# Reworked start-up of a gated tanh-recurrence kernel: gate biases moved off the TensorEngine, gate PSUM laid out per output half, loads and warm-up reordered, input scaling run one block further ahead

A Trainium2 kernel in raw Bass, reviewed for correctness before it was run.

## The reference

~~~python
import numpy as np
import jax
import jax.numpy as jnp
def _softmax(x, axis=-1):
    return jax.nn.softmax(x, axis=axis)
def _gelu(x):
    return jax.nn.gelu(x, approximate=True)
def _silu(x):
    return jax.nn.silu(x)
def _sigmoid(x):
    return jax.nn.sigmoid(x)
def _layernorm(x, axis=-1, eps=1e-05):
    m = jnp.mean(x, axis=axis, keepdims=True)
    v = jnp.var(x, axis=axis, keepdims=True)
    return (x - m) / jnp.sqrt(v + eps)
def _scatter_add(tgt, idx, src, axis=0):
    return tgt.at[idx].add(src)
def _segment_sum(src, seg, n):
    return jax.ops.segment_sum(src, seg, n)
kernel_name = 'mk_cond_resid_d2_seqx_r4_b7c9f4'
def setup_inputs(seed: int=0):
    np.random.seed(seed)
    _w = jnp.asarray
    def _rec_inputs():
        import jax
        import jax.numpy as jnp
        _rk = jax.random.key(seed)
        x = -0.000125 + 0.9999 * jax.random.normal(jax.random.fold_in(_rk, 1), (32, 256, 256), jnp.float32)
        _lenS = 256 - jax.random.randint(jax.random.fold_in(_rk, 7), (32,), 0, max(1, 256 // 4) + 1, jnp.int32)
        _lenS2 = 256 - jax.random.randint(jax.random.fold_in(_rk, 8), (32,), 0, max(1, 256 // 4) + 1, jnp.int32)
        cond_1024 = 0.00782532 + 1.00527 * jax.random.normal(jax.random.fold_in(_rk, 11), (32, 256), jnp.float32)
        return (x, cond_1024)
    x, cond_1024 = _rec_inputs()
    def _L0_cond_setup():
        import jax, jax.numpy as jnp
        import numpy as np
        INV_SQRT2 = 0.7071067811865476
        key = jax.random.key(seed)
        k1, k2, k3, k4 = jax.random.split(key, 4)
        B, N, d = (8, 1024, 256)
        scale = 1.0 / np.sqrt(d)
        return {'v': jax.random.normal(k1, (B, N, d), dtype=jnp.float32), 'q_pool': jax.random.normal(k2, (B, d), dtype=jnp.float32), 'W1': jax.random.normal(k3, (d, d), dtype=jnp.float32) * scale, 'b1': jnp.zeros((d,), dtype=jnp.float32), 'W2': jax.random.normal(k4, (d, d), dtype=jnp.float32) * scale, 'b2': jnp.zeros((d,), dtype=jnp.float32)}
    _L0_cond_all = _L0_cond_setup()
    _L0_cond_in = {k: v for k, v in _L0_cond_all.items() if k in ('W1', 'b1', 'W2', 'b2')}
    del _L0_cond_all
    def _L1_cond_setup():
        import jax, jax.numpy as jnp
        import numpy as np
        N, T, D, H = (64, 128, 256, 256)
        key = jax.random.key(seed)
        k1, k2, k3, k4 = jax.random.split(key, 4)
        x = jax.random.normal(k1, (N, T, D), dtype=jnp.float32)
        h0 = jax.random.normal(k2, (N, H), dtype=jnp.float32)
        Wx = jax.random.normal(k3, (D, H), dtype=jnp.float32) / np.sqrt(D)
        Wh = jax.random.normal(k4, (H, H), dtype=jnp.float32) / np.sqrt(H)
        b = jnp.zeros((H,), dtype=jnp.float32)
        return {'x': x, 'h0': h0, 'Wx': Wx, 'Wh': Wh, 'b': b}
    _L1_cond_all = _L1_cond_setup()
    _L1_cond_in = {k: v for k, v in _L1_cond_all.items() if k in ('Wx', 'Wh', 'b')}
    del _L1_cond_all
    return {'x': x, 'cond_1024': cond_1024, 'L0_cond_W1': _L0_cond_in['W1'], 'L0_cond_b1': _L0_cond_in['b1'], 'L0_cond_W2': _L0_cond_in['W2'], 'L0_cond_b2': _L0_cond_in['b2'], 'L1_cond_Wx': _L1_cond_in['Wx'], 'L1_cond_Wh': _L1_cond_in['Wh'], 'L1_cond_b': _L1_cond_in['b']}
def reference(x, cond_1024, L0_cond_W1, L0_cond_b1, L0_cond_W2, L0_cond_b2, L1_cond_Wx, L1_cond_Wh, L1_cond_b):
    import jax
    import jax.numpy as jnp
    def _L0_cond_ref(v, q_pool, W1, b1, W2, b2):
        import jax, jax.numpy as jnp
        import numpy as np
        INV_SQRT2 = 0.7071067811865476
        B, N, d = v.shape
        h = jax.nn.silu(q_pool @ W1.T + b1)
        gate = jax.nn.sigmoid(h @ W2.T + b2)[:, None, :]
        levels = int(np.log2(N))
        a = v
        details = []
        for _ in range(levels):
            e, o = (a[:, 0::2], a[:, 1::2])
            details.append((e - o) * INV_SQRT2)
            a = (e + o) * INV_SQRT2
        a = a * gate
        for dc in reversed(details):
            dc = dc * gate
            e = (a + dc) * INV_SQRT2
            o = (a - dc) * INV_SQRT2
            n = e.shape[1]
            a = jnp.stack([e, o], axis=2).reshape(B, 2 * n, d)
        return v + a
    def _L1_cond_ref(x, h0, Wx, Wh, b):
        import jax, jax.numpy as jnp
        import numpy as np
        N, T, D, H = (64, 128, 256, 256)
        xW = jnp.einsum('ntd,dh->nth', x, Wx) + b
        xW_t = jnp.swapaxes(xW, 0, 1)
        def step(prev_h, xw):
            next_h = jnp.tanh(prev_h @ Wh + xw)
            return (next_h, next_h)
        _, h_t = jax.lax.scan(step, h0, xW_t)
        return jnp.swapaxes(h_t, 0, 1)
    x = x + _L0_cond_ref(x, cond_1024, L0_cond_W1, L0_cond_b1, L0_cond_W2, L0_cond_b2)
    x = x + _L1_cond_ref(x, cond_1024, L1_cond_Wx, L1_cond_Wh, L1_cond_b)
    return x
_drawn_inputs = setup_inputs
def setup_inputs(seed=0):
    import zlib
    import numpy as np
    out = dict(_drawn_inputs(seed))
    spreads = {'L0_cond_b1': (0.0, 0.8), 'L0_cond_b2': (0.0, 0.8), 'L1_cond_b': (0.0, 0.475)}
    factors = {}
    for name, (base, spread) in spreads.items():
        noise = np.random.default_rng([zlib.crc32(name.encode()), seed]).standard_normal(out[name].shape)
        drawn = base * np.exp(spread * noise) if base else spread * noise
        out[name] = jnp.asarray(drawn.astype(out[name].dtype))
    for name, factor in factors.items():
        out[name] = (out[name] * factor).astype(out[name].dtype)
    return out
~~~

## The kernel before

This version passed the check below.

~~~python
from contextlib import ExitStack
import concourse.bass as bass
from concourse import mybir
F32 = mybir.dt.float32
BF16 = mybir.dt.bfloat16
F16 = mybir.dt.float16
ALU = mybir.AluOpType
ACT = mybir.ActivationFunctionType
P = 128
DMA = 16
F16_MAX = 65504.0
def build(nc, x, w1_cond, w2, wx, wh, rows, out):
    CHUNKS, HALVES, N = x.shape[1:]
    D = HALVES * P
    B = w1_cond.shape[2] - D
    CS = N // B
    T = CHUNKS * CS
    assert (B, D, T, CS) == (32, 256, 256, 16)
    BLOCKS = [(0, 0), (0, 1), (1, 1), (1, 0)]
    SPLIT = 3 * P
    with ExitStack() as ctx:
        def sb(name, shape, dt=F32):
            return ctx.enter_context(nc.sbuf_tensor(name, shape, dt))
        def sem(name):
            return ctx.enter_context(nc.semaphore(name))
        w1_t = sb("w1_t", [P, HALVES, D + B])
        w2_t = sb("w2_t", [P, HALVES, D])
        wx_sb = sb("wx_sb", [P, HALVES, D])
        wh_sb = sb("wh_sb", [P, HALVES * D])
        gate_b = sb("gate_b", [1, 2, D])
        factors = sb("factors", [1, 2, B])
        ones = sb("ones", [P, 256], BF16)
        wh_a = sb("wh_a", [P, SPLIT], F16)
        wh_b = sb("wh_b", [P, SPLIT], BF16)
        wh_c = sb("wh_c", [P, SPLIT], BF16)
        wh_rest = sb("wh_rest", [P, SPLIT])
        b_parts = sb("b_parts", [P, D])
        tanh_z = sb("tanh_z", [P, HALVES, B])
        silu2 = sb("silu2", [P, HALVES, B])
        g_t = sb("g_t", [P, HALVES, B])
        x1 = sb("x1", [P, CHUNKS, HALVES, N])
        h_t = sb("h_t", [P, CHUNKS, HALVES, N])
        h1 = sb("h1", [P, 2, HALVES, B], F16)
        h2 = sb("h2", [P, 2, HALVES, B], F16)
        bank = [[[ctx.enter_context(nc.psum_tensor(f"bank_{s}{e}{m}", [P, 512], F32)) for m in range(HALVES)]
                 for e in range(2)] for s in range(2)]
        pre = [[[b[:, 0:N // 2].rearrange("p (s b) -> p s b", b=B) for b in parity] for parity in slot]
               for slot in bank]
        z_ps = [bank[1][0][layer][:, 256:256 + HALVES * B].rearrange("p (m b) -> p m b", b=B) for layer in range(2)]
        rows_loaded = sem("rows_loaded")
        b_loaded = sem("b_loaded")
        w1_loaded = sem("w1_loaded")
        w2_loaded = sem("w2_loaded")
        wx_loaded = sem("wx_loaded")
        wh_loaded = sem("wh_loaded")
        x_first_loaded = sem("x_first_loaded")
        x_loaded = [sem(f"x_loaded_{c}") for c in range(CHUNKS)]
        ones_ready = sem("ones_ready")
        factors_ready = sem("factors_ready")
        b_cleared = sem("b_cleared")
        b_ready = sem("b_ready")
        wh_a_ready = sem("wh_a_ready")
        wh_rest_ready = sem("wh_rest_ready")
        wh_b_ready = sem("wh_b_ready")
        wh_c_ready = sem("wh_c_ready")
        z1_product = sem("z1_product")
        z2_product = sem("z2_product")
        tanh_z1_ready = sem("tanh_z1_ready")
        tanh_z2_ready = sem("tanh_z2_ready")
        silu_ready = sem("silu_ready")
        g_ready = sem("g_ready")
        x1_ready = sem("x1_ready")
        pre_ready = [sem(f"pre_ready_{m}") for m in range(HALVES)]
        h1_ready = [sem(f"h1_ready_{m}") for m in range(HALVES)]
        h_ready = [sem(f"h_ready_{m}") for m in range(HALVES)]
        h2_ready = [sem(f"h2_ready_{m}") for m in range(HALVES)]
        out_ready = sem("out_ready")
        out_stored = sem("out_stored")
        STORES = [(c, 0, CS, (c + 1) * CS // 2) for c in range(CHUNKS - 1)]
        STORES += [(CHUNKS - 1, 0, 8, T // 2 - 4), (CHUNKS - 1, 8, 4, T // 2 - 2), (CHUNKS - 1, 12, 2, T // 2 - 1),
                   (CHUNKS - 1, 14, 2, T // 2 + 1)]
        FIRST = N // 2
        BIAS_AT = {7: (0, 0), 8: (0, 1), 11: (1, 0), 12: (1, 1)}
        def high_half(tile):
            return tile.bitcast(BF16).rearrange("p (n two) -> p n two", two=2)[:, :, 1]
        block = ctx.enter_context(nc.Block())
        @block.sync
        def _(sp):
            sp.dma_start(w1_t[:], w1_cond).then_inc(w1_loaded, DMA)
            sp.dma_start(w2_t[:], w2).then_inc(w2_loaded, DMA)
            sp.dma_start(wx_sb[:], wx).then_inc(wx_loaded, DMA)
            sp.dma_start(x1[:, 0, :, 0:FIRST], x[:, 0, :, 0:FIRST]).then_inc(x_first_loaded, DMA)
            sp.dma_start(x1[:, 0, :, FIRST:N], x[:, 0, :, FIRST:N]).then_inc(x_loaded[0], DMA)
            sp.wait_ge(wh_loaded, DMA)
            sp.wait_ge(x_first_loaded, DMA)
            for c in range(1, CHUNKS):
                sp.dma_start(x1[:, c, :, :], x[:, c, :, :]).then_inc(x_loaded[c], DMA)
            for c, first, steps, count in STORES:
                sp.wait_ge(out_ready, count)
                cols = slice(first * B, (first + steps) * B)
                sp.dma_start(out[:, c, :, cols], h_t[:, c, :, cols]).then_inc(out_stored, DMA)
            sp.wait_ge(out_stored, DMA * len(STORES))
        @block.gpsimd
        def _(pool):
            nc.gpsimd.memset(b_parts[:], 0.0).then_inc(b_cleared, 1)
        @block.scalar
        def _(act):
            act.dma_start(gate_b[:], rows[:, 0:2, :]).then_inc(rows_loaded, DMA)
            act.dma_start(wh_sb[:], wh).then_inc(wh_loaded, DMA)
            act.wait_ge(b_cleared, 1)
            act.dma_start(b_parts[32:97:32, :], rows[0, 2:5, :]).then_inc(b_loaded, DMA)
            act.wait_ge(z1_product, 1)
            nc.scalar.activation(tanh_z[:], z_ps[0], ACT.Tanh, scale=0.5).then_inc(tanh_z1_ready, 1)
            act.wait_ge(wh_rest_ready, 1)
            nc.scalar.copy(wh_b[:], high_half(wh_rest[:])).then_inc(wh_b_ready, 1)
            act.wait_ge(z2_product, 1)
            nc.scalar.activation(tanh_z[:], z_ps[1], ACT.Tanh, scale=0.25).then_inc(tanh_z2_ready, 1)
            for t in range(T):
                c, s = t // CS, t % CS
                z_t = [pre[c % 2][s % 2][m][:, s // 2, :] for m in range(HALVES)]
                cols = slice(s * B, (s + 1) * B)
                act.wait_ge(pre_ready[0], t + 1)
                if t < T - 1:
                    nc.scalar.activation(h1[:, t % 2, 0, :], z_t[0], ACT.Tanh).then_inc(h1_ready[0], 1)
                nc.scalar.activation(h_t[:, c, 0, cols], z_t[0], ACT.Tanh).then_inc(h_ready[0], 1)
                act.wait_ge(pre_ready[1], t + 1)
                nc.scalar.activation(h_t[:, c, 1, cols], z_t[1], ACT.Tanh).then_inc(h_ready[1], 1)
                if t < T - 1:
                    nc.scalar.activation(h1[:, t % 2, 1, :], z_t[1], ACT.Tanh).then_inc(h1_ready[1], 1)
        @block.tensor
        def _(pe):
            def warm_up(n, into):
                for _ in range(n):
                    nc.tensor.matmul(into[:, 256:512], ones[:, 0:P], ones[:], start=True, stop=True)
            def gate_bias(layer):
                for m in range(HALVES):
                    nc.tensor.matmul(z_ps[layer][:, m, :], gate_b[:, layer, m * P:(m + 1) * P], factors[:, layer, :],
                                     start=(m == 0), stop=False, skip_group_check=True)
            def gate_layer(layer, w_t, operand, product):
                for k in range(HALVES):
                    for m in range(HALVES):
                        done = nc.tensor.matmul(z_ps[layer][:, m, :], w_t[:, k, m * P:(m + 1) * P], operand[:, k, :],
                                                start=False, stop=(k == HALVES - 1), skip_group_check=True)
                done.then_inc(product, 1)
            def lay_bias(c, e, m, opens=True):
                nc.tensor.matmul(pre[c % 2][e][m], high_half(b_parts[:, m * P:(m + 1) * P]), ones[:],
                                 start=opens, stop=False, skip_group_check=True)
            def lay_input(i):
                c, part = i // 16, i // 8 % 2
                e, k, m = (i % 2, i // 4 % 2, i // 2 % 2) if part else (i // 4 % 2, i // 2 % 2, i % 2)
                steps = slice(part * CS // 4, (part + 1) * CS // 4)
                moving = x1[:, c, k, :].rearrange("p (s e b) -> p s e b", e=2, b=B)[:, steps, e, :]
                return nc.tensor.matmul(pre[c % 2][e][m][:, steps, :], wx_sb[:, k, m * P:(m + 1) * P], moving,
                                        start=False, stop=False, skip_group_check=True)
            def recur(t, k, m, weights, h_part, start=False, stop=False):
                s, at = t % CS, BLOCKS.index((k, m)) * P
                return nc.tensor.matmul(pre[t // CS % 2][s % 2][m][:, s // 2, :], weights[:, at:at + P],
                                        h_part, start=start, stop=stop, skip_group_check=True)
            pe.wait_ge(ones_ready, 1)
            warm_up(11, bank[1][1][0])
            pe.wait_ge(factors_ready, 2)
            pe.wait_ge(rows_loaded, DMA)
            gate_bias(0)
            gate_bias(1)
            pe.wait_ge(w1_loaded, DMA)
            gate_layer(0, w1_t, w1_t[:, :, D:], z1_product)
            warm_up(3, bank[1][1][0])
            pe.wait_ge(w2_loaded, DMA)
            pe.wait_ge(silu_ready, 1)
            gate_layer(1, w2_t, silu2, z2_product)
            pe.wait_ge(wh_loaded, DMA)
            for m in range(HALVES):
                for k in range(HALVES):
                    recur(0, k, m, wh_sb, w1_t[:, k, D:], start=(k == 0))
            pe.wait_ge(b_ready, 2)
            lay_bias(0, 0, 0, opens=False)
            lay_bias(0, 0, 1, opens=False)
            lay_bias(0, 1, 0)
            lay_bias(0, 1, 1)
            pe.wait_ge(wx_loaded, DMA)
            for m in range(HALVES):
                for k in range(HALVES):
                    pe.wait_ge(x1_ready, k + 1)
                    done = lay_input(2 * k + m)
                done.then_inc(pre_ready[m], 1)
            def fill(t):
                if t == 0:
                    for i in range(4, 8):
                        pe.wait_ge(x1_ready, i // 2 + 1)
                        lay_input(i)
                elif t + 7 < CHUNKS * CS:
                    i = t + 7
                    pe.wait_ge(x1_ready, (i // 4 * 2 + i % 2 if i // 8 % 2 else i // 2) + 1)
                    lay_input(i)
                c, s = t // CS + 1, t % CS
                if c < CHUNKS and s in BIAS_AT:
                    lay_bias(c, *BIAS_AT[s])
                if t >= T - 7:
                    warm_up(2, bank[0][0][0])
            for t in range(T):
                if t > 0:
                    h1_last, h2_last = h1[:, (t - 1) % 2, :, :], h2[:, (t - 1) % 2, :, :]
                    h_last = h_t[:, (t - 1) // CS, 1, (t - 1) % CS * B:((t - 1) % CS + 1) * B]
                    pe.wait_ge(h1_ready[0], t)
                    if t == 1:
                        pe.wait_ge(wh_a_ready, 1)
                        pe.wait_ge(wh_b_ready, 1)
                        pe.wait_ge(wh_c_ready, 1)
                    for m in range(HALVES):
                        for weights in (wh_a, wh_b, wh_c):
                            recur(t, 0, m, weights, h1_last[:, 0, :])
                    pe.wait_ge(h_ready[1], t)
                    recur(t, 1, 0, wh_sb, h_last)
                    pe.wait_ge(h2_ready[0], t)
                    recur(t, 0, 0, wh_a, h2_last[:, 0, :], stop=True).then_inc(pre_ready[0], 1)
                    recur(t, 0, 1, wh_a, h2_last[:, 0, :])
                    pe.wait_ge(h1_ready[1], t)
                    for weights in (wh_a, wh_b, wh_c):
                        recur(t, 1, 1, weights, h1_last[:, 1, :])
                    pe.wait_ge(h2_ready[1], t)
                    recur(t, 1, 1, wh_a, h2_last[:, 1, :], stop=True).then_inc(pre_ready[1], 1)
                fill(t)
        @block.vector
        def _(dve):
            def scale(p):
                c, part = p // 8, p // 4 % 2
                e, k = (p % 2, p // 2 % 2) if part else (p // 2 % 2, p % 2)
                if p == 0:
                    dve.wait_ge(x_first_loaded, DMA)
                if p % 8 == (0 if c else 4):
                    dve.wait_ge(x_loaded[c], DMA)
                steps = slice(part * CS // 4, (part + 1) * CS // 4)
                cols = x1[:, c, k, :].rearrange("p (s e b) -> p s e b", e=2, b=B)[:, steps, e, :]
                nc.vector.tensor_tensor(cols, cols, g_t[:, k, :].unsqueeze(1).to_broadcast([P, CS // 4, B]), ALU.mult)\
                    .then_inc(x1_ready, 1)
            def add_out(t, halves=slice(0, HALVES)):
                c, cols = t // CS, slice(t % CS * B, (t % CS + 2) * B)
                nc.vector.tensor_tensor(h_t[:, c, halves, cols], h_t[:, c, halves, cols], x1[:, c, halves, cols],
                                        ALU.add).then_inc(out_ready, 1)
            nc.vector.memset(ones[:], 1.0).then_inc(ones_ready, 1)
            nc.vector.memset(factors[:, 0, :], 1.0).then_inc(factors_ready, 1)
            nc.vector.memset(factors[:, 1, :], 2.0).then_inc(factors_ready, 1)
            dve.wait_ge(b_loaded, DMA)
            nc.vector.tensor_tensor(b_parts[64:97, :], b_parts[64:97, :], high_half(b_parts[64:97, :]), ALU.subtract)\
                .then_inc(b_ready, 1)
            dve.wait_ge(b_ready, 1)
            nc.vector.tensor_tensor(b_parts[96:97, :], b_parts[96:97, :], high_half(b_parts[96:97, :]), ALU.subtract)\
                .then_inc(b_ready, 1)
            dve.wait_ge(wh_loaded, DMA)
            nc.vector.tensor_scalar(wh_a[:], wh_sb[:, 0:SPLIT], F16_MAX, -F16_MAX, ALU.min, ALU.max)\
                .then_inc(wh_a_ready, 1)
            dve.wait_ge(tanh_z1_ready, 1)
            nc.vector.scalar_tensor_tensor(out=silu2[:], in0=tanh_z[:], scalar=1.0, in1=z_ps[0],
                                           op0=ALU.add, op1=ALU.mult).then_inc(silu_ready, 1)
            dve.wait_ge(wh_a_ready, 1)
            nc.vector.tensor_tensor(wh_rest[:], wh_sb[:, 0:SPLIT], wh_a[:], ALU.subtract).then_inc(wh_rest_ready, 1)
            dve.wait_ge(wh_rest_ready, 1)
            nc.vector.tensor_tensor(wh_c[:], wh_rest[:], high_half(wh_rest[:]), ALU.subtract).then_inc(wh_c_ready, 1)
            dve.wait_ge(tanh_z2_ready, 1)
            nc.vector.tensor_scalar(g_t[:], tanh_z[:], 0.5, 2.5, ALU.mult, ALU.add).then_inc(g_ready, 1)
            dve.wait_ge(g_ready, 1)
            for p in range(4):
                scale(p)
            for t in range(T):
                c, s = t // CS, t % CS
                cols = slice(s * B, (s + 1) * B)
                for m in range(HALVES if t < T - 1 else 0):
                    dve.wait_ge(h1_ready[1] if m else h_ready[0], t + 1)
                    nc.vector.tensor_tensor(h2[:, t % 2, m, :], h_t[:, c, m, cols], h1[:, t % 2, m, :],
                                            ALU.subtract).then_inc(h2_ready[m], 1)
                if t == 0:
                    scale(4)
                elif t % 2 == 1 and (t + 9) // 2 < 8 * CHUNKS:
                    scale((t + 9) // 2)
                elif t % 2 == 0:
                    add_out(t - 2)
            for m in range(HALVES):
                dve.wait_ge(h2_ready[m], T - 1)
                dve.wait_ge(h_ready[m], T)
                add_out(T - 2, halves=slice(m, m + 1))
def kernel(**inputs):
    import numpy as np
    import concourse.bacc as bacc
    from concourse.bass_utils import run_bass_kernel_spmd
    def halves_apart(a):
        return np.asarray(a).reshape(2, P, -1).transpose(1, 0, 2)
    steps, features = inputs["x"].shape[1:]
    x = np.transpose(inputs["x"], (2, 1, 0)).reshape(2, P, steps // 16, -1)
    w1_cond = np.concatenate([np.transpose(inputs["L0_cond_W1"]), np.transpose(inputs["cond_1024"])], axis=1)
    b = inputs["L1_cond_b"]
    wh = np.asarray(inputs["L1_cond_Wh"]).reshape(2, P, 2, P)
    laid = {
        "x": x.transpose(1, 2, 0, 3),
        "w1_cond": halves_apart(w1_cond),
        "w2": halves_apart(np.transpose(inputs["L0_cond_W2"])),
        "wx": halves_apart(inputs["L1_cond_Wx"]),
        "wh": np.concatenate([wh[0, :, 0], wh[0, :, 1], wh[1, :, 1], wh[1, :, 0]], axis=1),
        "rows": np.stack([inputs["L0_cond_b1"], inputs["L0_cond_b2"], b, b, b])[None],
    }
    nc = bacc.Bacc("TRN2", target_bir_lowering=False, num_devices=1)
    arrays, args = {}, []
    for name, a in laid.items():
        a = np.ascontiguousarray(a)
        arrays[f"in_{name}"] = a
        args.append(nc.dram_tensor(f"in_{name}", a.shape, mybir.dt.from_np(a.dtype), kind="ExternalInput").ap())
    args.append(nc.dram_tensor("out_dram", laid["x"].shape, F32, kind="ExternalOutput").ap())
    build(nc, *args)
    r = run_bass_kernel_spmd(nc, [arrays], core_ids=[0])
    made = r.results[0]["out_dram"].transpose(2, 0, 1, 3).reshape(features, steps, -1)
    return np.ascontiguousarray(np.transpose(made, (2, 1, 0)))
~~~

## The change

The change shortens the time before the first recurrent step. The gate biases become per-partition columns, added by the VectorEngine in layer one and by the activation's `bias` in layer two, and each output half of a gate layer has its own PSUM bank so that its reader can start while the other half is computed. The first weight load is split over two issuing queues, the remaining loads and preparation work are reordered by urgency, and the warm-up matmuls need only half of `ones`. The gate matmuls stream four broadcast copies of their operand, and the input scaling runs one block further ahead.

~~~diff
--- before.py
+++ after.py
@@ -8,9 +8,9 @@
 ACT = mybir.ActivationFunctionType
 P = 128
 DMA = 16
 F16_MAX = 65504.0
-def build(nc, x, w1_cond, w2, wx, wh, rows, out):
+def build(nc, x, w1_cond, w2, wx, wh, b_cols, b_rows, out):
     CHUNKS, HALVES, N = x.shape[1:]
     D = HALVES * P
     B = w1_cond.shape[2] - D
     CS = N // B
@@ -26,16 +26,17 @@
         w1_t = sb("w1_t", [P, HALVES, D + B])
         w2_t = sb("w2_t", [P, HALVES, D])
         wx_sb = sb("wx_sb", [P, HALVES, D])
         wh_sb = sb("wh_sb", [P, HALVES * D])
-        gate_b = sb("gate_b", [1, 2, D])
-        factors = sb("factors", [1, 2, B])
+        bias = sb("bias", [P, 2 * HALVES])
+        half_b2 = sb("half_b2", [P, HALVES])
         ones = sb("ones", [P, 256], BF16)
         wh_a = sb("wh_a", [P, SPLIT], F16)
         wh_b = sb("wh_b", [P, SPLIT], BF16)
         wh_c = sb("wh_c", [P, SPLIT], BF16)
         wh_rest = sb("wh_rest", [P, SPLIT])
         b_parts = sb("b_parts", [P, D])
+        z = sb("z", [P, HALVES, B])
         tanh_z = sb("tanh_z", [P, HALVES, B])
         silu2 = sb("silu2", [P, HALVES, B])
         g_t = sb("g_t", [P, HALVES, B])
         x1 = sb("x1", [P, CHUNKS, HALVES, N])
@@ -45,27 +46,30 @@
         bank = [[[ctx.enter_context(nc.psum_tensor(f"bank_{s}{e}{m}", [P, 512], F32)) for m in range(HALVES)]
                  for e in range(2)] for s in range(2)]
         pre = [[[b[:, 0:N // 2].rearrange("p (s b) -> p s b", b=B) for b in parity] for parity in slot]
                for slot in bank]
-        z_ps = [bank[1][0][layer][:, 256:256 + HALVES * B].rearrange("p (m b) -> p m b", b=B) for layer in range(2)]
-        rows_loaded = sem("rows_loaded")
+        COPIES = 4
+        z_ps = [[bank[1][0][m][:, 256 + layer * P:256 + (layer + 1) * P].rearrange("p (n b) -> p n b", b=B)
+                 for m in range(HALVES)] for layer in range(2)]
+        bias_loaded = sem("bias_loaded")
         b_loaded = sem("b_loaded")
-        w1_loaded = sem("w1_loaded")
+        w1_loaded = [sem(f"w1_loaded_{k}") for k in range(HALVES)]
         w2_loaded = sem("w2_loaded")
         wx_loaded = sem("wx_loaded")
         wh_loaded = sem("wh_loaded")
         x_first_loaded = sem("x_first_loaded")
         x_loaded = [sem(f"x_loaded_{c}") for c in range(CHUNKS)]
         ones_ready = sem("ones_ready")
-        factors_ready = sem("factors_ready")
+        half_b2_ready = sem("half_b2_ready")
         b_cleared = sem("b_cleared")
         b_ready = sem("b_ready")
         wh_a_ready = sem("wh_a_ready")
         wh_rest_ready = sem("wh_rest_ready")
         wh_b_ready = sem("wh_b_ready")
         wh_c_ready = sem("wh_c_ready")
         z1_product = sem("z1_product")
         z2_product = sem("z2_product")
+        z_ready = sem("z_ready")
         tanh_z1_ready = sem("tanh_z1_ready")
         tanh_z2_ready = sem("tanh_z2_ready")
         silu_ready = sem("silu_ready")
         g_ready = sem("g_ready")
@@ -85,15 +89,16 @@
             return tile.bitcast(BF16).rearrange("p (n two) -> p n two", two=2)[:, :, 1]
         block = ctx.enter_context(nc.Block())
         @block.sync
         def _(sp):
-            sp.dma_start(w1_t[:], w1_cond).then_inc(w1_loaded, DMA)
+            sp.dma_start(w1_t[:, 0, :], w1_cond[:, 0, :]).then_inc(w1_loaded[0], DMA)
+            sp.dma_start(wh_sb[:], wh).then_inc(wh_loaded, DMA)
             sp.dma_start(w2_t[:], w2).then_inc(w2_loaded, DMA)
+            sp.dma_start(x1[:, 0, :, 0:FIRST], x[:, 0, :, 0:FIRST]).then_inc(x_first_loaded, DMA)
             sp.dma_start(wx_sb[:], wx).then_inc(wx_loaded, DMA)
-            sp.dma_start(x1[:, 0, :, 0:FIRST], x[:, 0, :, 0:FIRST]).then_inc(x_first_loaded, DMA)
             sp.dma_start(x1[:, 0, :, FIRST:N], x[:, 0, :, FIRST:N]).then_inc(x_loaded[0], DMA)
-            sp.wait_ge(wh_loaded, DMA)
-            sp.wait_ge(x_first_loaded, DMA)
+            sp.wait_ge(w2_loaded, DMA)
+            sp.wait_ge(wx_loaded, DMA)
             for c in range(1, CHUNKS):
                 sp.dma_start(x1[:, c, :, :], x[:, c, :, :]).then_inc(x_loaded[c], DMA)
             for c, first, steps, count in STORES:
                 sp.wait_ge(out_ready, count)
@@ -104,18 +109,21 @@
         def _(pool):
             nc.gpsimd.memset(b_parts[:], 0.0).then_inc(b_cleared, 1)
         @block.scalar
         def _(act):
-            act.dma_start(gate_b[:], rows[:, 0:2, :]).then_inc(rows_loaded, DMA)
-            act.dma_start(wh_sb[:], wh).then_inc(wh_loaded, DMA)
+            act.dma_start(w1_t[:, 1, :], w1_cond[:, 1, :]).then_inc(w1_loaded[1], DMA)
+            act.dma_start(bias[:], b_cols).then_inc(bias_loaded, DMA)
             act.wait_ge(b_cleared, 1)
-            act.dma_start(b_parts[32:97:32, :], rows[0, 2:5, :]).then_inc(b_loaded, DMA)
-            act.wait_ge(z1_product, 1)
-            nc.scalar.activation(tanh_z[:], z_ps[0], ACT.Tanh, scale=0.5).then_inc(tanh_z1_ready, 1)
+            act.dma_start(b_parts[32:97:32, :], b_rows).then_inc(b_loaded, DMA)
+            act.wait_ge(z_ready, HALVES)
+            nc.scalar.activation(tanh_z[:], z[:], ACT.Tanh, scale=0.5).then_inc(tanh_z1_ready, 1)
             act.wait_ge(wh_rest_ready, 1)
             nc.scalar.copy(wh_b[:], high_half(wh_rest[:])).then_inc(wh_b_ready, 1)
-            act.wait_ge(z2_product, 1)
-            nc.scalar.activation(tanh_z[:], z_ps[1], ACT.Tanh, scale=0.25).then_inc(tanh_z2_ready, 1)
+            act.wait_ge(half_b2_ready, 1)
+            for m in range(HALVES):
+                act.wait_ge(z2_product, m + 1)
+                nc.scalar.activation(tanh_z[:, m, :], z_ps[1][m][:, 0, :], ACT.Tanh, bias=half_b2[:, m:m + 1],
+                                     scale=0.25).then_inc(tanh_z2_ready, 1)
             for t in range(T):
                 c, s = t // CS, t % CS
                 z_t = [pre[c % 2][s % 2][m][:, s // 2, :] for m in range(HALVES)]
                 cols = slice(s * B, (s + 1) * B)
@@ -130,19 +138,18 @@
         @block.tensor
         def _(pe):
             def warm_up(n, into):
                 for _ in range(n):
-                    nc.tensor.matmul(into[:, 256:512], ones[:, 0:P], ones[:], start=True, stop=True)
-            def gate_bias(layer):
+                    nc.tensor.matmul(into[:, 256:256 + P], ones[:, 0:P], ones[:, 0:P], start=True, stop=True)
+            def gate_layer(layer, w_t, operand, product, loaded):
                 for m in range(HALVES):
-                    nc.tensor.matmul(z_ps[layer][:, m, :], gate_b[:, layer, m * P:(m + 1) * P], factors[:, layer, :],
-                                     start=(m == 0), stop=False, skip_group_check=True)
-            def gate_layer(layer, w_t, operand, product):
-                for k in range(HALVES):
-                    for m in range(HALVES):
-                        done = nc.tensor.matmul(z_ps[layer][:, m, :], w_t[:, k, m * P:(m + 1) * P], operand[:, k, :],
-                                                start=False, stop=(k == HALVES - 1), skip_group_check=True)
-                done.then_inc(product, 1)
+                    for k in range(HALVES):
+                        if m == 0 and loaded:
+                            pe.wait_ge(loaded[k], DMA)
+                        done = nc.tensor.matmul(z_ps[layer][m], w_t[:, k, m * P:(m + 1) * P],
+                                                operand[:, k, :].unsqueeze(1).to_broadcast([P, COPIES, B]),
+                                                start=(k == 0), stop=(k == HALVES - 1))
+                    done.then_inc(product, 1)
             def lay_bias(c, e, m, opens=True):
                 nc.tensor.matmul(pre[c % 2][e][m], high_half(b_parts[:, m * P:(m + 1) * P]), ones[:],
                                  start=opens, stop=False, skip_group_check=True)
             def lay_input(i):
@@ -156,23 +163,20 @@
                 s, at = t % CS, BLOCKS.index((k, m)) * P
                 return nc.tensor.matmul(pre[t // CS % 2][s % 2][m][:, s // 2, :], weights[:, at:at + P],
                                         h_part, start=start, stop=stop, skip_group_check=True)
             pe.wait_ge(ones_ready, 1)
-            warm_up(11, bank[1][1][0])
-            pe.wait_ge(factors_ready, 2)
-            pe.wait_ge(rows_loaded, DMA)
-            gate_bias(0)
-            gate_bias(1)
-            pe.wait_ge(w1_loaded, DMA)
-            gate_layer(0, w1_t, w1_t[:, :, D:], z1_product)
-            warm_up(3, bank[1][1][0])
+            warm_up(23, bank[1][1][0])
+            gate_layer(0, w1_t, w1_t[:, :, D:], z1_product, w1_loaded)
+            pe.wait_ge(wh_loaded, DMA)
+            for k in range(HALVES):
+                recur(0, k, 0, wh_sb, w1_t[:, k, D:], start=(k == 0))
+            warm_up(4, bank[1][1][0])
             pe.wait_ge(w2_loaded, DMA)
             pe.wait_ge(silu_ready, 1)
-            gate_layer(1, w2_t, silu2, z2_product)
-            pe.wait_ge(wh_loaded, DMA)
-            for m in range(HALVES):
-                for k in range(HALVES):
-                    recur(0, k, m, wh_sb, w1_t[:, k, D:], start=(k == 0))
+            gate_layer(1, w2_t, silu2, z2_product, None)
+            for k in range(HALVES):
+                recur(0, k, 1, wh_sb, w1_t[:, k, D:], start=(k == 0))
+            pe.wait_ge(ones_ready, 2)
             pe.wait_ge(b_ready, 2)
             lay_bias(0, 0, 0, opens=False)
             lay_bias(0, 0, 1, opens=False)
             lay_bias(0, 1, 0)
@@ -183,21 +187,21 @@
                     pe.wait_ge(x1_ready, k + 1)
                     done = lay_input(2 * k + m)
                 done.then_inc(pre_ready[m], 1)
             def fill(t):
+                c, s = t // CS + 1, t % CS
+                if c < CHUNKS and s in BIAS_AT:
+                    lay_bias(c, *BIAS_AT[s])
                 if t == 0:
                     for i in range(4, 8):
                         pe.wait_ge(x1_ready, i // 2 + 1)
                         lay_input(i)
                 elif t + 7 < CHUNKS * CS:
                     i = t + 7
                     pe.wait_ge(x1_ready, (i // 4 * 2 + i % 2 if i // 8 % 2 else i // 2) + 1)
                     lay_input(i)
-                c, s = t // CS + 1, t % CS
-                if c < CHUNKS and s in BIAS_AT:
-                    lay_bias(c, *BIAS_AT[s])
                 if t >= T - 7:
-                    warm_up(2, bank[0][0][0])
+                    warm_up(4, bank[0][0][0])
             for t in range(T):
                 if t > 0:
                     h1_last, h2_last = h1[:, (t - 1) % 2, :, :], h2[:, (t - 1) % 2, :, :]
                     h_last = h_t[:, (t - 1) // CS, 1, (t - 1) % CS * B:((t - 1) % CS + 1) * B]
@@ -236,31 +240,37 @@
             def add_out(t, halves=slice(0, HALVES)):
                 c, cols = t // CS, slice(t % CS * B, (t % CS + 2) * B)
                 nc.vector.tensor_tensor(h_t[:, c, halves, cols], h_t[:, c, halves, cols], x1[:, c, halves, cols],
                                         ALU.add).then_inc(out_ready, 1)
-            nc.vector.memset(ones[:], 1.0).then_inc(ones_ready, 1)
-            nc.vector.memset(factors[:, 0, :], 1.0).then_inc(factors_ready, 1)
-            nc.vector.memset(factors[:, 1, :], 2.0).then_inc(factors_ready, 1)
+            nc.vector.memset(ones[:, 0:P], 1.0).then_inc(ones_ready, 1)
+            nc.vector.memset(ones[:, P:2 * P], 1.0).then_inc(ones_ready, 1)
+            dve.wait_ge(bias_loaded, DMA)
+            nc.vector.tensor_scalar(half_b2[:], bias[:, HALVES:2 * HALVES], 0.5, None, ALU.mult)\
+                .then_inc(half_b2_ready, 1)
+            for m in range(HALVES):
+                dve.wait_ge(z1_product, m + 1)
+                nc.vector.tensor_scalar(z[:, m, :], z_ps[0][m][:, 0, :], bias[:, m:m + 1], None, ALU.add)\
+                    .then_inc(z_ready, 1)
+            dve.wait_ge(tanh_z1_ready, 1)
+            nc.vector.scalar_tensor_tensor(out=silu2[:], in0=tanh_z[:], scalar=1.0, in1=z[:],
+                                           op0=ALU.add, op1=ALU.mult).then_inc(silu_ready, 1)
+            dve.wait_ge(wh_loaded, DMA)
+            nc.vector.tensor_scalar(wh_a[:], wh_sb[:, 0:SPLIT], F16_MAX, -F16_MAX, ALU.min, ALU.max)\
+                .then_inc(wh_a_ready, 1)
             dve.wait_ge(b_loaded, DMA)
             nc.vector.tensor_tensor(b_parts[64:97, :], b_parts[64:97, :], high_half(b_parts[64:97, :]), ALU.subtract)\
                 .then_inc(b_ready, 1)
             dve.wait_ge(b_ready, 1)
             nc.vector.tensor_tensor(b_parts[96:97, :], b_parts[96:97, :], high_half(b_parts[96:97, :]), ALU.subtract)\
                 .then_inc(b_ready, 1)
-            dve.wait_ge(wh_loaded, DMA)
-            nc.vector.tensor_scalar(wh_a[:], wh_sb[:, 0:SPLIT], F16_MAX, -F16_MAX, ALU.min, ALU.max)\
-                .then_inc(wh_a_ready, 1)
-            dve.wait_ge(tanh_z1_ready, 1)
-            nc.vector.scalar_tensor_tensor(out=silu2[:], in0=tanh_z[:], scalar=1.0, in1=z_ps[0],
-                                           op0=ALU.add, op1=ALU.mult).then_inc(silu_ready, 1)
             dve.wait_ge(wh_a_ready, 1)
             nc.vector.tensor_tensor(wh_rest[:], wh_sb[:, 0:SPLIT], wh_a[:], ALU.subtract).then_inc(wh_rest_ready, 1)
             dve.wait_ge(wh_rest_ready, 1)
             nc.vector.tensor_tensor(wh_c[:], wh_rest[:], high_half(wh_rest[:]), ALU.subtract).then_inc(wh_c_ready, 1)
-            dve.wait_ge(tanh_z2_ready, 1)
+            dve.wait_ge(tanh_z2_ready, HALVES)
             nc.vector.tensor_scalar(g_t[:], tanh_z[:], 0.5, 2.5, ALU.mult, ALU.add).then_inc(g_ready, 1)
             dve.wait_ge(g_ready, 1)
-            for p in range(4):
+            for p in range(5):
                 scale(p)
             for t in range(T):
                 c, s = t // CS, t % CS
                 cols = slice(s * B, (s + 1) * B)
@@ -268,11 +278,11 @@
                     dve.wait_ge(h1_ready[1] if m else h_ready[0], t + 1)
                     nc.vector.tensor_tensor(h2[:, t % 2, m, :], h_t[:, c, m, cols], h1[:, t % 2, m, :],
                                             ALU.subtract).then_inc(h2_ready[m], 1)
                 if t == 0:
-                    scale(4)
-                elif t % 2 == 1 and (t + 9) // 2 < 8 * CHUNKS:
-                    scale((t + 9) // 2)
+                    scale(5)
+                elif t % 2 == 1 and (t + 11) // 2 < 8 * CHUNKS:
+                    scale((t + 11) // 2)
                 elif t % 2 == 0:
                     add_out(t - 2)
             for m in range(HALVES):
                 dve.wait_ge(h2_ready[m], T - 1)
@@ -286,17 +296,18 @@
         return np.asarray(a).reshape(2, P, -1).transpose(1, 0, 2)
     steps, features = inputs["x"].shape[1:]
     x = np.transpose(inputs["x"], (2, 1, 0)).reshape(2, P, steps // 16, -1)
     w1_cond = np.concatenate([np.transpose(inputs["L0_cond_W1"]), np.transpose(inputs["cond_1024"])], axis=1)
-    b = inputs["L1_cond_b"]
+    b = np.asarray(inputs["L1_cond_b"])
     wh = np.asarray(inputs["L1_cond_Wh"]).reshape(2, P, 2, P)
     laid = {
         "x": x.transpose(1, 2, 0, 3),
         "w1_cond": halves_apart(w1_cond),
         "w2": halves_apart(np.transpose(inputs["L0_cond_W2"])),
         "wx": halves_apart(inputs["L1_cond_Wx"]),
         "wh": np.concatenate([wh[0, :, 0], wh[0, :, 1], wh[1, :, 1], wh[1, :, 0]], axis=1),
-        "rows": np.stack([inputs["L0_cond_b1"], inputs["L0_cond_b2"], b, b, b])[None],
+        "b_cols": np.concatenate([np.asarray(inputs["L0_cond_b1"]).reshape(2, P), np.asarray(inputs["L0_cond_b2"]).reshape(2, P)]).T,
+        "b_rows": np.stack([b, b, b]),
     }
     nc = bacc.Bacc("TRN2", target_bir_lowering=False, num_devices=1)
     arrays, args = {}, []
     for name, a in laid.items():
~~~

## The check

The check is the build for the chip, then a run in the instruction-level simulator with its race detector on. The run must end, and the outputs must be finite and agree with the reference within bounds. The ways it can end:

A. it passes
B. a data race: two accesses to the same memory (SBUF, PSUM or DRAM) that nothing orders, a PSUM bank conflict among them
C. a semaphore race: a wait that different increments can meet, or an increment or clear that is not ordered with a wait and can change what the wait sees
D. deadlock or hang: instructions wait on each other for ever, whether the build finds the cycle, the simulator stops, or the run times out
E. NaN or inf turns up in an output or on the way
F. wrong values: finite, but they differ from the reference by more than the check allows
G. a read of memory that was never written or still holds another tile's data, or an access out of bounds
H. the build refuses the kernel: no space, an operand or instruction that the hardware rules do not allow, or a check of the builder such as low-precision accumulation
I. the chip stops the program with an error

## The review, before the run

**Gate PSUM.** `z_ps[layer][m]` is `bank[1][0][m]`, columns 256–383 for layer 0 and 384–511 for layer 1.
- The DVE reads `z_ps[0][0]` after `z1_product` ≥ 1 while PE writes m=1, which is in another bank.
- PE then touches `bank[0][0][0]` (`recur`) and `bank[1][1][0]` (warm-up). It returns to `bank[1][0][*]` only after `pe.wait_ge(silu_ready, 1)`, which follows both DVE reads.
- In layer 1, ACT reads `bank[1][0][0]` while PE writes `bank[1][0][1]`, then `bank[0][0][1]`.
- The banks are next written by `lay_bias(1, 0, m)` at t=7 and t=8, long after ACT's reads.

**Written bits.** Each gate group is start at k=0 and stop at k=1 on one AP, alone in its bank.
- The Trainium skill's PSUM page says a start clears the bits of the whole 2 KiB bank, but not its data. No open group shares these banks.
- In `bank[0][0][m]`, `recur(0, 0, m, start=True)` clears the bits and sets columns 0–31. `lay_bias(..., opens=False)` then adds there and overwrites columns 32–255, as before.
- The late warm-up writes `bank[0][0][0]` for t ≥ 249, when only slot 1 is live.

**Half-initialised `ones`.** This place deserves the least trust. Warm-up reads only `ones[:, 0:P]` after `ones_ready` ≥ 1. `lay_bias` reads all of `ones`, behind `pe.wait_ge(ones_ready, 2)`. Both increments come from DVE in program order, as with `x1_ready`, so the first wait has one possible source.

**`tanh_z` reuse.** ACT's second write waits on `z2_product`, which follows `silu_ready`, so the DVE read of the first contents is finished. `g_t` waits for `tanh_z2_ready` ≥ 2, matching two increments.

**`z`, `half_b2`, `bias`.** `bias_loaded` is awaited before either use of `bias`. ACT waits `z_ready` ≥ 2. The DVE's own later read of `z` is covered by `tanh_z1_ready`. ACT waits `half_b2_ready`.

**Loads.** `w1_loaded` is now two semaphores, one per queue, and m=0 waits on both. PE waits `wh_loaded` before the first `recur`. Each in-flight load has its own semaphore. The new SP waits on `w2_loaded` and `wx_loaded` follow the issue of those loads.

**Deadlock.** DVE order is z, silu, `wh_a`, `b_parts`, `wh_rest`, `wh_c`, then the wait on `tanh_z2_ready`. ACT waits `z_ready`, `wh_rest_ready`, `half_b2_ready`, `z2_product`. The `b_parts` load was issued by ACT before any of these and needs only the Pool memset. No cycle exists.

**Scaling schedule.** p runs 0–4 up front, 5 at t=0, then (t+11)/2 on odd t: 6 at t=1, 7 at t=3, 127 at t=243. There is no gap or repeat. p=4 waits `x_loaded[0]` and p=8 waits `x_loaded[1]`, so PE's `x1_ready` thresholds still name the right blocks.

**`fill` order.** Bias now precedes input within a trip. Chunk 1's (0,0) bias is at t=7 and its first input at t=9; (1,0) is at t=11 and its input at t=13. For t=1..8, the input parity (t+7)%2 differs from the parity ACT is reading. For t=9..15 the input goes to the other slot; at t=16 it goes to e=1 while ACT reads e=0.

**Arithmetic.** `silu2` is (tanh(z/2)+1)·z = 2·silu. The second tanh is 0.25·(2·silu·W2ᵀ)+b2/2, which is the half-argument of the sigmoid. `b_cols` transposed gives column m = b1[mP+p] and column 2+m = b2[mP+p], matching the output partitions. `g_t` is 2+gate.

**Shapes and legality.** The moving operand is [128,4,32] with a zero middle step, into a [128,4,32] output within one bank. `tensor_scalar` takes one [P,1] pointer and no second scalar. `b_rows` is [3,256] into three partitions. Argument order in `build` matches `laid`. Residual risk is a builder objection to the broadcast operand or the `None` scalar.

A 93%, B 2%, C 1%, D 1%, E 0.5%, F 1%, G 0.5%, H 1%, I 0%.

Forecast: A

## The result

The version passed the check. It also gave the right result on a Trainium2 chip.

## Why

The version passed, and a run on a Trainium2 chip gave the right result. No earlier try or run with a part left out is shown. What follows is therefore argued from the code, and every slip named below is not run.

**Gate results in PSUM.** Readers now start after one output half, while the TensorEngine still writes the other. This is safe because `z_ps[layer][m]` lies in `bank[1][0][m]`, so the two halves are in different banks.
- In layer 0 the DVE waits with `dve.wait_ge(z1_product, m + 1)`. In layer 1 ACT waits with `act.wait_ge(z2_product, m + 1)`.
- Each `m` increments the product once, on its last matmul, because `done.then_inc(product, 1)` now stands inside the loop over `m`.
- Layer 1 reuses the same two banks at columns 384–511. It starts only after `pe.wait_ge(silu_ready, 1)`. The DVE makes that increment after both of its reads of `z_ps[0]`.
- The old layout kept both halves of a layer in one bank. With the new early reads, nothing would have kept the DVE or ACT from reading a bank that the TensorEngine was writing.

**Accumulation state.** The bias matmuls that opened the old groups are gone, so each half now opens with `start=(k == 0)`. With `start=False` left in place, the first product would have been added or written according to leftover bits.

Splitting the step-0 `recur` calls does no harm. Each `m` has its own `bank[0][0][m]`, is opened by its own `start`, and gets `lay_bias(..., opens=False)` afterwards.

**`ones` in two halves.** The early warm-up reads only `ones[:, 0:P]` behind `pe.wait_ge(ones_ready, 1)`. `lay_bias` reads all 256 columns, and `pe.wait_ge(ones_ready, 2)` stands before its first call. Without that second wait, no wait on `ones_ready` itself would order `lay_bias` after the second memset; the waits on later DVE increments, such as `pe.wait_ge(b_ready, 2)`, would. The old `warm_up`, with its 256-column operand, could have read the second half before it was written.

**Split weight load.** The halves of `w1_t` travel on two queues with one semaphore each, and `pe.wait_ge(loaded[k], DMA)` runs for both `k` before any product with that half. The Trainium skill's page "DMA: Bandwidth & Descriptors" warns that two DMAs in flight on one semaphore can satisfy a wait before the first has fully landed. One shared semaphore waited at 16 would have had that fault.

**Reuse of `tanh_z`.** ACT writes it again per half after `z2_product`, which follows `silu_ready`, which follows the DVE's read. The final read waits for `HALVES` increments. A wait for 1 would have let `g_t` read the second half too early.

**Numbers.** `silu2` is twice the silu. So 0.25 times the layer-1 product plus b2/2 is half of the sigmoid's argument, and `half_b2` supplies exactly b2/2. Passing `bias` unhalved would have doubled b2 in the gate.

**Scaling order.** Blocks 0–4 run first, 5 at t=0, and `(t + 11) // 2` on odd t gives 6 at t=1 up to 127 at t=243. Order and count are unchanged, so the `x1_ready` thresholds still name the same blocks. Had the up-front range grown alone, block 4 would have been scaled twice.

**Bias before input in `fill`.** Chunk 1's bias for e=0 is laid at t=7 and 8, and its first input at t=9. For e=1 the bias is at t=11 and 12, and the input at t=13. The swap within a trip changes neither order.

The evidence does not settle whether the change saves time, nor whether the margins would survive other shapes; the code asserts one shape.

## On a chip

The Trainium skill's PSUM page says that the chip neither arbitrates nor stalls when two engines meet in one bank and quadrant, and that its written-bits keep what the previous kernel left. An overlap in one bank raises an error there, and a missing opening flag can give wrong numbers with no error. The code's waits, separate banks and opening `start` flags answer them here, and the chip run gave the right result. How many chip runs there were, and under what earlier bank state, is not shown.

## The review in hindsight

The forecast was right. The step that decided it was the trace of the gate banks: "It returns to `bank[1][0][*]` only after `pe.wait_ge(silu_ready, 1)`, which follows both DVE reads." That closes the reuse of the two banks by layer 1. The line before it closes the other new overlap, a reader in one half's bank while the other half is still being computed, because m=1 "is in another bank".

The check of `ones` also mattered. The review matched each reader's column range to its own threshold, 128 columns at 1 and 256 columns at 2. The scaling schedule was counted to its end, 127 at t=243, which rules out a skipped or repeated block.

The residual doubt about the broadcast operand and the `None` scalar is answered by the result: the builder took both. No real flaw shows in the steps.

## What to carry to other kernels

When a change lets a reader start on half of a result in PSUM, check that the halves lie in different banks or quadrants, that each half raises its own increment, and that the last reader waits for all of them. When one load or memset is split in two, match every reader's range to the pieces its wait covers, and give each DMA in flight its own semaphore unless the wait takes their total. When a producer is moved further ahead, list its indices from first to last to see that none is skipped or repeated.
